# Chunked masked attention layer with normalisation, then a graph-attention layer

A Trainium2 kernel in Tile, and a series of changes to it. Each change is traced through the code, then its result is given.

`gnn_layer` walks 8 batches, 4 query blocks and 8 key chunks as 256 steps. `scores` issues TensorE matmuls, a VectorE clamp against the FP8 `limit` tiles and a ScalarE exponential, and `weigh` accumulates each chunk's context and sums in PSUM. Each chunk is scaled by the inverse of its sums, which travel through DRAM, and every chunk after a block's first is added into `acc` on GpSimd. `finish` projects, normalises, adds the residual and stores `x1`. Masks, statistics, projections and `finish` are Python generators in `aside`, stepped by `advance` and `drain`; their interleaving fixes program order, while the framework derives semaphores and slot waits. `gat_fast` then computes the second layer from `x1`, and `gat_layer` recomputes it when `verdict` is nonzero.

## The inputs

The reference program's inputs, by name, type and shape:

~~~text
x: float32 [8, 2048, 256]
adj: int32 [2048, 2048]
L0_gnn_Wq: float32 [256, 256]
L0_gnn_bq: float32 [256]
L0_gnn_Wk: float32 [256, 256]
L0_gnn_bk: float32 [256]
L0_gnn_Wv: float32 [256, 256]
L0_gnn_bv: float32 [256]
L0_gnn_Wo: float32 [256, 256]
L0_gnn_bo: float32 [256]
L0_gnn_gamma: float32 [256]
L0_gnn_beta: float32 [256]
L1_gnn_W: float32 [256, 256]
L1_gnn_a: float32 [128]
~~~

## The kernel

This version passes the check below.

~~~python
from contextlib import ExitStack
import concourse.bass as bass
import concourse.tile as tile
from concourse import mybir
from concourse.masks import make_identity
from concourse._compat import with_exitstack
F32 = mybir.dt.float32
BF16 = mybir.dt.bfloat16
I32 = mybir.dt.int32
FP8 = mybir.dt.float8e5
AF = mybir.ActivationFunctionType
ALU = mybir.AluOpType
PSUM = bass.MemoryType.PSUM
P = 128
EPS = 1e-5
GONE = -float(2**53)
NEG_MAX = -3.0e38
EDGE = 80.0
FULL = 57344.0
SHIFT = 30.0
def bcast(ap, axis, n):
    ap = ap.unsqueeze(axis)
    shape = list(ap.shape)
    shape[axis] = n
    return ap.broadcast_to(shape)
def mean_rstd(nc, small, mv, n, tag):
    rstd = small.tile([P, n], F32, tag=tag, name=tag)
    nc.vector.tensor_scalar(rstd, mv[:, :, 1], EPS, None, ALU.add)
    nc.scalar.activation(rstd, rstd, AF.Sqrt)
    nc.vector.reciprocal(rstd, rstd)
    return rstd
def row_stats(nc, small, mv, row):
    st = small.tile([P, 6], F32, tag="st", name="st")
    nc.vector.bn_stats(st, row)
    nc.vector.bn_aggr(mv, st)
@with_exitstack
def gnn_layer(ctx, tc, x, adj, Wq, bq, Wk, bk, Wv, bv, Wo, bo, gamma, beta, x1, ident, dram):
    nc = tc.nc
    B, N, F = x.shape
    H = 4
    DH = F // H
    QB = 512
    NQB = N // QB
    NKT = N // P
    NCH = N // 256
    NT = QB // P
    FC = F // P
    const = ctx.enter_context(tc.tile_pool(name="g_const", bufs=1))
    rows = ctx.enter_context(tc.tile_pool(name="g_rows", bufs=6))
    work = ctx.enter_context(tc.tile_pool(name="g_work", bufs=2))
    small = ctx.enter_context(tc.tile_pool(name="g_small", bufs=4))
    ps_big = ctx.enter_context(tc.tile_pool(name="g_ps_big", bufs=2, space=PSUM))
    ps_one = ctx.enter_context(tc.tile_pool(name="g_ps_one", bufs=1, space=PSUM))
    def aux(dtype=F32):
        n = 512 if dtype == F32 else 1024
        return ps_one.tile([P, n], dtype, tag="aux", name="aux")
    identb = const.tile([P, P], BF16, tag="identb", name="identb")
    nc.vector.tensor_copy(identb, ident)
    ones = const.tile([P, 32], F32, tag="ones", name="ones")
    nc.vector.memset(ones, 1.0)
    ones3 = const.tile([3, P], BF16, tag="ones3", name="ones3")
    nc.vector.memset(ones3, 1.0)
    def load_x(b, blk):
        xb = rows.tile([P, NT, F], F32, tag="x", name="x", bufs=3)
        nc.sync.dma_start(
            xb, x[b, blk * QB : (blk + 1) * QB, :].rearrange("(t p) f -> p t f", p=P)
        )
        return xb
    stats = {}
    def statistics(b):
        mv = small.tile([P, NKT, 2], F32, tag="mv", name="mv", bufs=2)
        for blk in range(NQB):
            xb = load_x(b, blk)
            for t in range(NT):
                row_stats(nc, small, mv[:, blk * NT + t, :], xb[:, t, :])
                if t % 2:
                    yield
        rstd = small.tile([P, NKT], F32, tag="rstd", name="rstd", bufs=3)
        nc.vector.tensor_scalar(rstd, mv[:, :, 1], EPS, None, ALU.add)
        nc.scalar.activation(rstd, rstd, AF.Sqrt)
        nc.vector.reciprocal(rstd, rstd)
        off = small.tile([P, NKT], F32, tag="off", name="off", bufs=3)
        nc.vector.scalar_tensor_tensor(off, mv[:, :, 0], -1.0, rstd, ALU.mult, ALU.mult)
        stats[b] = rstd, off
        yield
    wT = {}
    for name, w in (("q", Wq), ("k", Wk), ("v", Wv), ("o", Wo)):
        raw = work.tile([P, FC, F], F32, tag="o", name="w_raw")
        nc.sync.dma_start(raw, w.rearrange("(c p) f -> p c f", p=P))
        if name == "o":
            got = work.tile([P, FC, F], F32, tag="o", name="w_halves")
            for oc in range(FC):
                nc.vector.tensor_copy(
                    got[:, oc, :].rearrange("p (s h d) -> p h s d", s=2, h=H),
                    raw[:, oc, :].rearrange("p (h s d) -> p h s d", s=2, h=H),
                )
            raw = got
        ps = aux().rearrange("p (c f) -> p c f", c=2)
        for oc in range(FC):
            for ic in range(FC):
                nc.tensor.transpose(
                    ps[:, ic, oc * P : (oc + 1) * P], raw[:, oc, ic * P : (ic + 1) * P], ident
                )
        wT[name] = const.tile([P, FC, F], F32, tag=f"w{name}", name=f"w{name}")
        nc.scalar.copy(wT[name], ps)
    bcol = {}
    for name, v in (("q", bq), ("k", bk)):
        bcol[name] = const.tile([P, FC], F32, tag=f"b{name}", name=f"b{name}")
        nc.sync.dma_start(bcol[name], v.rearrange("(c p) -> p c", p=P))
    brow = {}
    for name, v in (("v", bv), ("gamma", gamma), ("beta", beta)):
        brow[name] = const.tile([P, F], F32, tag=f"r{name}", name=f"r{name}")
        nc.sync.dma_start(brow[name], v.partition_broadcast(P))
    rest = work.tile([1, F], F32, tag="o", name="bo")
    nc.sync.dma_start(rest, bo.unsqueeze(0))
    bo_parts = work.tile([1, 3, F], BF16, tag="o", name="bo_parts")
    for k in range(3):
        nc.vector.tensor_copy(bo_parts[:, k, :], rest)
        if k < 2:
            nc.vector.tensor_tensor(rest, rest, bo_parts[:, k, :], ALU.subtract)
    bo3 = const.tile([3, F], BF16, tag="bo3", name="bo3")
    nc.sync.dma_start(bo3, bo_parts)
    limit = [
        const.tile([P, NKT, QB], FP8, tag=f"limit{qb}", name=f"limit{qb}") for qb in range(NQB)
    ]
    made = []
    def make_limit(qb):
        for t in range(NT):
            q0 = qb * QB + t * P
            for half in range(2):
                a = rows.tile([P, 1024], I32, tag="E", name="adj_in", bufs=8)
                nc.sync.dma_start(a, adj[q0 : q0 + P, half * 1024 : (half + 1) * 1024])
                m = work.tile([P, 1024], BF16, tag="o", name="mask_in")
                nc.vector.tensor_scalar(m, a, 0.0, 2.0 * EDGE, ALU.not_equal, ALU.mult)
                ps = aux(BF16).rearrange("p (k q) -> p k q", q=P)
                for k in range(8):
                    nc.tensor.transpose(ps[:, k, :], m[:, k * P : (k + 1) * P], identb)
                nc.scalar.activation(
                    limit[qb][:, half * 8 : (half + 1) * 8, t * P : (t + 1) * P],
                    ps, AF.Copy, bias=-EDGE, saturate=False,
                )
                if (t, half) == (NT - 1, 1):
                    made.append(qb)
                yield
    def project(b, qs, ks, vs):
        rstd, off = stats[b]
        for blk in range(NQB):
            while b and here[0] < ((b - 1) * NQB + (NQB - 1 if blk > 1 else blk)) * NCH + 2 * blk - 2:
                yield False
            xb = load_x(b, blk)
            hT = work.tile([P, FC, QB], F32, tag="hT", name="hT")
            for two in range(NT // 2):
                ps = aux().rearrange("p (t c r) -> p c t r", t=2, c=FC)
                for u in range(2):
                    t = 2 * two + u
                    n = blk * NT + t
                    h = work.tile([P, F], F32, tag="h", name="h")
                    nc.scalar.activation(
                        h, xb[:, t, :], AF.Relu, scale=rstd[:, n : n + 1], bias=off[:, n : n + 1]
                    )
                    for c in range(FC):
                        nc.tensor.transpose(
                            ps[:, c, u, :], h[:, c * P : (c + 1) * P], ident
                        )
                nc.scalar.copy(
                    hT[:, :, two * 256 : (two + 1) * 256].rearrange("p c (t r) -> p c t r", t=2), ps
                )
                yield
            for name, to in (("q", qs), ("k", ks)):
                r = rows.tile(
                    [P, FC, QB], F32, tag=name, name=f"{name}T", bufs=5 if name == "q" else 6
                )
                for oc in range(FC):
                    ps = aux()
                    for ic in range(FC):
                        nc.tensor.matmul(
                            ps,
                            wT[name][:, ic, oc * P : (oc + 1) * P],
                            hT[:, ic, :],
                            start=(ic == 0),
                            stop=(ic == FC - 1),
                        )
                    nc.scalar.activation(
                        r[:, oc, :], ps, AF.Identity, bias=bcol[name][:, oc : oc + 1]
                    )
                    if oc == FC - 1:
                        to.append(r)
                    yield
            r = rows.tile([P, NT, F], F32, tag="v", name="v")
            for two in range(NT // 2):
                ps = aux().rearrange("p (t f) -> p t f", t=2)
                for u in range(2):
                    t = 2 * two + u
                    for ic in range(FC):
                        nc.tensor.matmul(
                            ps[:, u, :],
                            hT[:, ic, t * P : (t + 1) * P],
                            wT["v"][:, ic, :],
                            start=(ic == 0),
                            stop=(ic == FC - 1),
                        )
                nc.vector.tensor_tensor(
                    r[:, 2 * two : 2 * two + 2, :], ps, bcast(brow["v"], 1, 2), ALU.add
                )
                if two == 1:
                    vs.append(r)
                yield
    def scores(qb, kt, hp, qs, ks):
        ps = ps_big.tile([P, 2, QB], F32, tag="big", name="big")
        for hh in range(2):
            own = slice(hh * DH, (hh + 1) * DH)
            nc.tensor.matmul(
                ps[:, hh, :],
                ks[kt // NT][own, hp, (kt % NT) * P : (kt % NT + 1) * P],
                qs[qb][own, hp, :],
                start=True,
                stop=True,
            )
        e = rows.tile([P, 2, QB], F32, tag="E", name="E", bufs=8)
        nc.vector.scalar_tensor_tensor(
            e, ps, -EDGE, bcast(limit[qb][:, kt, :], 1, 2), ALU.max, ALU.min
        )
        nc.scalar.activation(e, e, AF.Exp, scale=0.125)
        return e
    def weigh(kt, es, vs, both, sums, first):
        for part in range(3):
            for h in range(H):
                mine = slice(h * DH + 32 * part, h * DH + 32 * part + 32)
                at = slice(32 * h, 32 * h + 32)
                nc.tensor.matmul(
                    both[at, part, :] if part < 2 else sums[at, :],
                    vs[kt // NT][:, kt % NT, mine] if part < 2 else ones,
                    es[h // 2][:, h % 2, :],
                    start=first,
                    stop=not first,
                )
    def evacuate(both, sums):
        c = work.tile([P, 2, QB], F32, tag="c", name="c", bufs=3)
        nc.scalar.copy(c, both)
        s = work.tile([P, QB], F32, tag="s", name="s")
        nc.scalar.copy(s, sums)
        held = dram.tile([H, QB], F32, tag="sums", name="sums", bufs=3)
        nc.sync.dma_start(held, s[0:P:32, :])
        got = small.tile([P, 16], F32, tag="sum", name="sum")
        nc.sync.dma_start(got, held.rearrange("h (j i) -> (h j) i", i=16))
        return c, got
    def invert(got):
        nc.vector.reciprocal(got, got)
        held = dram.tile([H, QB], F32, tag="inv", name="inv", bufs=3)
        nc.sync.dma_start(held.rearrange("h (j i) -> (h j) i", i=16), got)
        r = work.tile([P, QB], F32, tag="r", name="r")
        for h in range(H):
            nc.sync.dma_start(r[32 * h : 32 * h + 32, :], held[h, :].partition_broadcast(32))
        return r
    def accumulate(acc, c, r, first):
        nc.vector.tensor_tensor(acc if first else c, c, bcast(r, 1, 2), ALU.mult)
        if not first:
            nc.gpsimd.tensor_tensor(acc, acc, c, ALU.add)
    def finish(b, qb, acc):
        rstd, off = stats[b]
        xb = load_x(b, qb)
        o = work.tile([P, NT, F], F32, tag="o", name="o")
        mv2 = small.tile([P, NT, 2], F32, tag="mv2", name="mv2", bufs=2)
        for two in range(NT // 2):
            ps = aux().rearrange("p (t f) -> p t f", t=2)
            for u in range(2):
                t = 2 * two + u
                n = qb * NT + t
                for part in range(2):
                    nc.tensor.matmul(
                        ps[:, u, :],
                        acc[:, part, t * P : (t + 1) * P],
                        wT["o"][:, part, :],
                        start=(part == 0),
                        stop=False,
                    )
                nc.tensor.matmul(ps[:, u, :], ones3, bo3, start=False, stop=True)
                nc.scalar.activation(
                    o[:, t, :], xb[:, t, :], AF.Relu, scale=rstd[:, n : n + 1], bias=off[:, n : n + 1]
                )
            mine = o[:, 2 * two : 2 * two + 2, :]
            nc.vector.tensor_tensor(mine, mine, ps, ALU.add)
            yield
            for u in range(2):
                t = 2 * two + u
                row_stats(nc, small, mv2[:, t, :], o[:, t, :])
            yield
        rstd2 = mean_rstd(nc, small, mv2, NT, "rstd2")
        for t in range(NT):
            nc.vector.tensor_scalar(
                o[:, t, :], o[:, t, :], mv2[:, t, 0:1], rstd2[:, t : t + 1],
                ALU.subtract, ALU.mult,
            )
        nc.gpsimd.tensor_tensor(o, o, bcast(brow["gamma"], 1, NT), ALU.mult)
        nc.gpsimd.tensor_tensor(o, o, bcast(brow["beta"], 1, NT), ALU.add)
        nc.gpsimd.tensor_tensor(o, o, xb, ALU.add)
        nc.sync.dma_start(
            x1[b][qb * QB : (qb + 1) * QB, :].rearrange("(t p) f -> p t f", p=P), o
        )
        yield
    aside = []
    here = [0]
    def advance():
        for steps_of in list(aside):
            got = next(steps_of, aside)
            if got is None:
                return True
            if got is aside:
                aside.remove(steps_of)
        return False
    def drain(until=lambda: False):
        while not until() and advance():
            pass
    qkv = {}
    def batch(b):
        yield from statistics(b)
        qkv[b] = ([], [], [])
        yield from project(b, *qkv[b])
    steps = [(b, qb, c) for b in range(B) for qb in range(NQB) for c in range(NCH)]
    aside.append(make_limit(0))
    drain()
    aside.append(batch(0))
    accs = {}
    def prepared(step):
        b, qb, c = step
        drain(lambda: qb in made and b in qkv and len(qkv[b][1]) > c // 2)
        qs, ks, _ = qkv[b]
        for kt in (2 * c, 2 * c + 1):
            es = []
            for hp in range(2):
                es.append(scores(qb, kt, hp, qs, ks))
            yield es
    ready = list(prepared(steps[0]))
    evacuated, inverted = [], []
    for n in range(len(steps) + 2):
        coming = prepared(steps[n + 1]) if n + 1 < len(steps) else iter(())
        following = []
        here[0] = n
        if n < len(steps):
            b, qb, c = steps[n]
            if b == 0 and c == 0 and qb + 1 < NQB:
                aside.append(make_limit(qb + 1))
            if (qb, c) == (0, 2) and b + 1 < B:
                aside.append(batch(b + 1))
            drain(lambda: len(qkv[b][2]) > c // 2)
            both = ps_one.tile([P, 2, QB], F32, tag="both", name="both")
            sums = ps_one.tile([P, QB], F32, tag="sums", name="sums")
        for k in range(2):
            following += [e for e in (next(coming, None),) if e]
            if n < len(steps):
                weigh(2 * c + k, ready[k], qkv[b][2], both, sums, k == 0)
            if k == 1:
                if inverted:
                    (b0, qb0, c0), chunk, r = inverted.pop()
                    if c0 == 0:
                        accs[qb0] = work.tile([P, 2, QB], F32, tag="acc", name="acc")
                    accumulate(accs[qb0], chunk, r, c0 == 0)
                    if c0 == NCH - 1:
                        aside.insert(0, finish(b0, qb0, accs[qb0]))
                if evacuated:
                    step, chunk, got = evacuated.pop()
                    inverted.append((step, chunk, invert(got)))
                if n < len(steps):
                    evacuated.append((steps[n], *evacuate(both, sums)))
            advance()
        ready = following
    drain()
@with_exitstack
def gat_fast(ctx, tc, x1, adj, W, a, out, ident, dram, verdict):
    nc = tc.nc
    B, N, F = out.shape
    H = 4
    D = F // H
    BLK = 512
    NB = N // BLK
    NT = BLK // P
    NI = N // P
    FC = F // P
    const = ctx.enter_context(tc.tile_pool(name="f_const", bufs=1))
    rows = ctx.enter_context(tc.tile_pool(name="f_rows", bufs=6))
    work = ctx.enter_context(tc.tile_pool(name="f_work", bufs=2))
    small = ctx.enter_context(tc.tile_pool(name="f_small", bufs=2))
    ps_ctx = ctx.enter_context(tc.tile_pool(name="f_ps_ctx", bufs=1, space=PSUM))
    ps_pj = ctx.enter_context(tc.tile_pool(name="f_ps_pj", bufs=1, space=PSUM))
    def pj(dtype=F32):
        return ps_pj.tile([P, 1024 if dtype == F32 else 2048], dtype, tag="pj", name="pj")
    identb = const.tile([P, P], BF16, tag="identb", name="identb")
    nc.vector.tensor_copy(identb, ident)
    ones = const.tile([P, 32], F32, tag="ones", name="ones")
    nc.vector.memset(ones, 1.0)
    worst = const.tile([P, 2], F32, tag="worst", name="worst")
    nc.vector.memset(worst, 0.0)
    mask = const.tile([P, NI, N], FP8, tag="mask", name="mask")
    for i in range(NI):
        raw = rows.tile([P, N], I32, tag="e", name="adj_in")
        nc.sync.dma_start(raw, adj[i * P : (i + 1) * P, :])
        m = work.tile([P, N], BF16, tag="z", name="mask_in", bufs=1)
        nc.vector.tensor_scalar(m, raw, 0.0, None, ALU.is_gt)
        ps = pj(BF16).rearrange("p (k q) -> p k q", q=P)
        for k in range(NI):
            nc.tensor.transpose(ps[:, k, :], m[:, k * P : (k + 1) * P], identb)
        nc.scalar.activation(mask[:, :, i * P : (i + 1) * P], ps, AF.Copy, scale=FULL, saturate=False)
    w_sb = const.tile([P, FC, F], F32, tag="w", name="w")
    nc.sync.dma_start(w_sb, W.rearrange("(c p) f -> p c f", p=P))
    a_sb = const.tile([P, 2, D], F32, tag="a", name="a")
    nc.sync.dma_start(a_sb, a.rearrange("(s d) -> s d", s=2).partition_broadcast(P))
    wa = const.tile([P, FC, 64], F32, tag="wa", name="wa")
    nc.vector.memset(wa, 0.0)
    for ic in range(FC):
        for s in range(2):
            prod = small.tile([P, H, D], F32, tag="prod", name="prod")
            nc.vector.tensor_tensor(
                prod, w_sb[:, ic, :].rearrange("p (h d) -> p h d", h=H), bcast(a_sb[:, s, :], 1, H), ALU.mult
            )
            nc.vector.tensor_reduce(
                wa[:, ic, 32 * s : 32 * s + H], prod, mybir.AxisListType.X, ALU.add
            )
    def load_x(b):
        xs = []
        for blk in range(NB):
            xb = rows.tile([P, NT, F], F32, tag="x", name="x", bufs=4)
            nc.sync.dma_start(
                xb, x1[b][blk * BLK : (blk + 1) * BLK, :].rearrange("(t p) f -> p t f", p=P)
            )
            xs.append(xb)
        return xs
    def stats(xs):
        mv = small.tile([P, NI, 2], F32, tag="mv", name="mv")
        for n in range(NI):
            row_stats(nc, small, mv[:, n, :], xs[n // NT][:, n % NT, :])
        return mv, mean_rstd(nc, small, mv, NI, "rstd")
    def turn(blk, xs, mv, rstd):
        ps = pj().rearrange("p (c f) -> p c f", c=2)
        for t in range(NT):
            n = blk * NT + t
            h = work.tile([P, F], F32, tag="h", name="h")
            nc.vector.tensor_scalar(
                h, xs[blk][:, t, :], mv[:, n, 0:1], rstd[:, n : n + 1], ALU.subtract, ALU.mult
            )
            for c in range(FC):
                nc.tensor.transpose(
                    ps[:, c, t * P : (t + 1) * P], h[:, c * P : (c + 1) * P], ident
                )
        hT = work.tile([P, FC, BLK], F32, tag="hT", name="hT", bufs=1)
        nc.scalar.activation(hT, ps, AF.Relu)
        return hT
    def queries(hT):
        ps = pj().rearrange("p (t f) -> p t f", t=NT)
        for t in range(NT):
            for ic in range(FC):
                nc.tensor.matmul(
                    ps[:, t, :],
                    hT[:, ic, t * P : (t + 1) * P],
                    w_sb[:, ic, :],
                    start=(ic == 0),
                    stop=(ic == FC - 1),
                )
        qn = rows.tile([P, NT, F], F32, tag="qn", name="qn", bufs=8)
        nc.scalar.copy(qn, ps)
        return qn
    def terms(blk, hT, er):
        ps = pj()[:64, :BLK]
        for ic in range(FC):
            nc.tensor.matmul(
                ps, wa[:, ic, :], hT[:, ic, :], start=(ic == 0), stop=(ic == FC - 1)
            )
        nc.vector.tensor_copy(er[:, blk * BLK : (blk + 1) * BLK], ps)
    def spread(b, er):
        nc.vector.tensor_reduce(er[:, N : N + 1], er[:, :N], mybir.AxisListType.X, ALU.max)
        nc.vector.tensor_reduce(er[:, N + 1 : N + 2], er[:, :N], mybir.AxisListType.X, ALU.min)
        held = dram.tile([2 * H, N + 2], F32, tag=f"er{b}", name=f"er{b}")
        nc.sync.dma_start(held[:H, :], er[:H, :])
        nc.sync.dma_start(held[H:, :], er[32 : 32 + H, :])
        gm = small.tile([P, 2 * H, 2], F32, tag="gm", name="gm")
        nc.sync.dma_start(gm, held[:, N:].partition_broadcast(P))
        ps = pj().rearrange("p (n k) -> p n k", k=64)
        for n in range(NI):
            nc.tensor.transpose(ps[:, n, :], er[:, n * P : (n + 1) * P], ident[:64, :64])
        off = small.tile([P, H], F32, tag="off", name="off")
        nc.vector.tensor_scalar(off, gm[:, H:, 0], -0.2, -SHIFT, ALU.mult, ALU.add)
        up = small.tile([P, 2, H], F32, tag="up", name="up")
        nc.vector.tensor_tensor(up[:, 0, :], gm[:, :H, 0], gm[:, H:, 0], ALU.add)
        nc.vector.tensor_tensor(up[:, 1, :], gm[:, H:, 0], gm[:, H:, 1], ALU.subtract)
        nc.vector.tensor_scalar(up[:, 1, :], up[:, 1, :], 0.25, None, ALU.mult)
        most = small.tile([P, 1], F32, tag="most", name="most")
        nc.vector.tensor_reduce(most, up, mybir.AxisListType.XY, ALU.max)
        nc.vector.tensor_tensor(worst[:, 0:1], worst[:, 0:1], most, ALU.max)
        up_col = small.tile([P, NI, H], F32, tag="up_col", name="up_col")
        low_col = small.tile([P, NI, H], F32, tag="low_col", name="low_col")
        nc.vector.tensor_tensor(up_col, ps[:, :, 32 : 32 + H], bcast(off, 1, NI), ALU.add)
        nc.vector.scalar_tensor_tensor(
            low_col, ps[:, :, 32 : 32 + H], 0.2, bcast(off, 1, NI), ALU.mult, ALU.add
        )
        nc.scalar.activation(low_col, low_col, AF.Exp)
        return held, up_col, low_col
    def sources(held, hp):
        es = []
        for hh in range(2):
            e = rows.tile([P, N], F32, tag="es", name="es", bufs=4)
            nc.sync.dma_start(e, held[2 * hp + hh, :N].partition_broadcast(P))
            es.append(e)
        return es
    def weights(jt, hp, es, up_col, low_col):
        got = []
        for hh in range(2):
            h = 2 * hp + hh
            e = rows.tile([P, N], F32, tag="e", name="e")
            nc.scalar.activation(e, es[hh], AF.Exp, scale=0.8, bias=up_col[:, jt, h : h + 1])
            nc.vector.scalar_tensor_tensor(
                e, e, low_col[:, jt, h : h + 1], mask[:, jt, :], ALU.max, ALU.min
            )
            got.append(e)
        return got
    def weigh(jt, hp, es, qn, acc, den):
        first, last = jt == 0, jt == NI - 1
        for blk in range(NB):
            for q in range(4):
                nc.tensor.matmul(
                    acc[32 * q : 32 * q + 32, blk, :],
                    qn[jt // NT][:, jt % NT, hp * P + 32 * q : hp * P + 32 * q + 32],
                    es[q // 2][:, blk * BLK : (blk + 1) * BLK],
                    start=first,
                    stop=last,
                )
        for s in range(2):
            for q in range(4):
                blk = 2 * s + q % 2
                nc.tensor.matmul(
                    den[32 * q : 32 * q + 32, s, :],
                    ones,
                    es[q // 2][:, blk * BLK : (blk + 1) * BLK],
                    start=first,
                    stop=last,
                )
    def evacuate(acc, den):
        cT = work.tile([P, NB, BLK], F32, tag="cT", name="cT", bufs=1)
        dT = work.tile([P, 2, BLK], F32, tag="dT", name="dT", bufs=1)
        for blk in range(NB):
            nc.scalar.copy(cT[:, blk, :], acc[:, blk, :])
        for s in range(2):
            nc.vector.tensor_copy(dT[:, s, :], den[:, s, :])
        return cT, dT
    def inverse(dT):
        ps = pj().rearrange("p (s c q r) -> p s c q r", s=2, c=4, q=4)
        for s in range(2):
            for c in range(4):
                nc.tensor.transpose(
                    ps[:, s, c, :, :].rearrange("p q r -> p (q r)"), dT[:, s, c * P : (c + 1) * P], ident
                )
        r = small.tile([P, NI, 2], F32, tag="r", name="r")
        for s in range(2):
            for hh in range(2):
                nc.vector.reciprocal(
                    r.rearrange("p (s u c) h -> p s c u h", s=2, u=2)[:, s, :, :, hh],
                    ps[:, s, :, 2 * hh : 2 * hh + 2, 0],
                )
        most = small.tile([P, 1], F32, tag="most", name="most_r")
        nc.vector.tensor_reduce(most, r, mybir.AxisListType.XY, ALU.max)
        nc.vector.tensor_tensor(worst[:, 1:2], worst[:, 1:2], most, ALU.max)
        return r
    def half(to, blk, hp):
        mine = to[blk * BLK : (blk + 1) * BLK, hp * P : (hp + 1) * P]
        return mine.rearrange("(t p) f -> p t f", p=P)
    def finish(b, hp, two, cT, r):
        ps = pj().rearrange("p (n f) -> p n f", f=P)
        for n in range(8):
            nc.tensor.transpose(
                ps[:, n, :], cT[:, 2 * two + n // NT, (n % NT) * P : (n % NT + 1) * P], ident
            )
        xh = []
        for k in range(2):
            xh.append(work.tile([P, NT, P], F32, tag="xh", name="xh"))
            nc.sync.dma_start(xh[k], half(x1[b], 2 * two + k, hp))
        z = work.tile([P, 8, P], F32, tag="z", name="z", bufs=1)
        nc.vector.tensor_tensor(
            z.rearrange("p n (h d) -> p (n h) d", h=2),
            ps.rearrange("p n (h d) -> p (n h) d", h=2),
            bcast(r[:, 8 * two : 8 * two + 8, :].rearrange("p n h -> p (n h)"), 2, D),
            ALU.mult,
        )
        low = work.tile([P, 8, P], F32, tag="low", name="low", bufs=1)
        nc.scalar.activation(low, z, AF.Relu, scale=-1.0)
        nc.scalar.activation(low, low, AF.Exp, scale=-1.0)
        nc.vector.scalar_tensor_tensor(z, z, 0.0, low, ALU.max, ALU.add)
        for k in range(2):
            nc.vector.scalar_tensor_tensor(
                xh[k], z[:, k * NT : (k + 1) * NT, :], -1.0, xh[k], ALU.add, ALU.add
            )
            nc.sync.dma_start(half(out[b], 2 * two + k, hp), xh[k])
    def preparation(b, got):
        xs = load_x(b)
        mv, rstd = stats(xs)
        er = work.tile([64, N + 2], F32, tag="er", name="er", bufs=1)
        qn = []
        for blk in range(NB):
            hT = turn(blk, xs, mv, rstd)
            yield
            qn.append(queries(hT))
            yield
            terms(blk, hT, er)
            yield
        held, up_col, low_col = spread(b, er)
        got.append((qn, held, up_col, low_col))
        yield
    def ending(b, hp, acc, den):
        cT, dT = evacuate(acc, den)
        yield
        r = inverse(dT)
        yield
        for two in range(2):
            finish(b, hp, two, cT, r)
            yield
    got = []
    for _ in preparation(0, got):
        pass
    qn, held, up_col, low_col = got.pop()
    es = {0: sources(held, 0)}
    ready = weights(0, 0, es[0], up_col, low_col)
    end = iter(())
    for b in range(B):
        prepare = iter(())
        for hp in range(2):
            acc = ps_ctx.tile([P, NB, BLK], F32, tag="acc", name="acc")
            den = ps_ctx.tile([P, 2, BLK], F32, tag="den", name="den")
            for jt in range(NI):
                now = ready
                if hp == 0 and jt == 4:
                    es[1] = sources(held, 1)
                if hp == 0 and jt == 5 and b + 1 < B:
                    prepare = preparation(b + 1, got)
                if jt + 1 < NI:
                    ready = weights(jt + 1, hp, es[hp], up_col, low_col)
                elif hp == 0:
                    ready = weights(0, 1, es[1], up_col, low_col)
                else:
                    for _ in prepare:
                        pass
                    if got:
                        after = got.pop()
                        es = {0: sources(after[1], 0)}
                        ready = weights(0, 0, es[0], after[2], after[3])
                if next(end, end) is end:
                    next(prepare, None)
                weigh(jt, hp, now, qn, acc, den)
            for _ in end:
                pass
            end = ending(b, hp, acc, den)
            next(end)
        if b + 1 < B:
            qn, held, up_col, low_col = after
    for _ in end:
        pass
    bad = small.tile([P, 2], F32, tag="bad", name="bad")
    nc.vector.tensor_scalar(bad[:, 0:1], worst[:, 0:1], 50.0, None, ALU.is_gt)
    nc.vector.tensor_scalar(bad[:, 1:2], worst[:, 1:2], 1e35, None, ALU.is_gt)
    ps = pj()
    nc.tensor.matmul(ps[:1, :2], ones[:, 0:1], bad, start=True, stop=True)
    total = small.tile([1, 1], F32, tag="total", name="total")
    nc.vector.tensor_reduce(total, ps[:1, :2], mybir.AxisListType.X, ALU.add)
    nc.vector.tensor_scalar(verdict, total, 0.0, None, ALU.is_gt)
@with_exitstack
def gat_layer(ctx, tc, x1, adj, W, a, out, ident):
    nc = tc.nc
    B, N, F = out.shape
    H = 4
    D = F // H
    BLK = 512
    NB = N // BLK
    NT = BLK // P
    NI = N // P
    FC = F // P
    const = ctx.enter_context(tc.tile_pool(name="a_const", bufs=1))
    rows = ctx.enter_context(tc.tile_pool(name="a_rows", bufs=5))
    wide = ctx.enter_context(tc.tile_pool(name="a_wide", bufs=3))
    work = ctx.enter_context(tc.tile_pool(name="a_work", bufs=2))
    small = ctx.enter_context(tc.tile_pool(name="a_small", bufs=4))
    ps_big = ctx.enter_context(tc.tile_pool(name="a_ps_big", bufs=2, space=PSUM))
    ps_pj = ctx.enter_context(tc.tile_pool(name="a_ps_pj", bufs=1, space=PSUM))
    ps_o = ctx.enter_context(tc.tile_pool(name="a_ps_o", bufs=2, space=PSUM))
    def load_x(b, blk):
        xb = rows.tile([P, NT, F], F32, tag="x", name="x")
        nc.sync.dma_start(
            xb, x1[b][blk * BLK : (blk + 1) * BLK, :].rearrange("(t p) f -> p t f", p=P)
        )
        return xb
    first = [load_x(0, blk) for blk in range(NB)]
    w_sb = const.tile([P, FC, F], F32, tag="w", name="w")
    nc.sync.dma_start(w_sb, W.rearrange("(c p) f -> p c f", p=P))
    a_src = const.tile([P, 2], F32, tag="a_src", name="a_src")
    nc.vector.memset(a_src, 0.0)
    a_col = const.tile([P, 1], F32, tag="a_col", name="a_col")
    for hh in range(2):
        own = slice(hh * D, (hh + 1) * D)
        nc.sync.dma_start(a_src[own, hh : hh + 1], a[:D].unsqueeze(1))
        nc.sync.dma_start(a_col[own, :], a[D:].unsqueeze(1))
    a_dst = const.tile([P, P], F32, tag="a_dst", name="a_dst")
    nc.vector.tensor_copy(a_dst, a_col.broadcast_to([P, P]))
    mask = []
    for i in range(NI):
        raw = wide.tile([P, N], I32, tag="wide", name="adj_in")
        nc.sync.dma_start(raw, adj[i * P : (i + 1) * P, :])
        m = const.tile([P, N], BF16, tag=f"mask{i}", name=f"mask{i}")
        nc.vector.tensor_scalar(m, raw, 0.0, GONE, ALU.is_le, ALU.mult)
        mask.append(m)
    def pj():
        return ps_pj.tile([P, 1024], F32, tag="pj", name="pj")
    def project(xb):
        mv = small.tile([P, NT, 2], F32, tag="mv", name="mv", bufs=2)
        for t in range(NT):
            row_stats(nc, small, mv[:, t, :], xb[:, t, :])
        rstd = mean_rstd(nc, small, mv, NT, "rstd")
        ps = pj().rearrange("p (c f) -> p c f", c=2)
        for t in range(NT):
            h = work.tile([P, F], F32, tag="h", name="h")
            nc.vector.tensor_scalar(h, xb[:, t, :], mv[:, t, 0:1], 0.0, ALU.subtract, ALU.max)
            nc.scalar.activation(h, h, AF.Copy, scale=rstd[:, t : t + 1])
            for c in range(FC):
                nc.tensor.transpose(
                    ps[:, c, t * P : (t + 1) * P], h[:, c * P : (c + 1) * P], ident
                )
        hT = work.tile([P, FC, BLK], F32, tag="hT", name="hT", bufs=1)
        nc.scalar.copy(hT, ps)
        ps = pj().rearrange("p (t f) -> p t f", t=NT)
        for t in range(NT):
            for ic in range(FC):
                nc.tensor.matmul(
                    ps[:, t, :],
                    hT[:, ic, t * P : (t + 1) * P],
                    w_sb[:, ic, :],
                    start=(ic == 0),
                    stop=(ic == FC - 1),
                )
        qn = rows.tile([P, NT, F], F32, tag="qn", name="qn", bufs=7)
        nc.vector.tensor_copy(qn, ps)
        ps = pj().rearrange("p (c f) -> p c f", c=2)
        for oc in range(FC):
            for ic in range(FC):
                nc.tensor.matmul(
                    ps[:, oc, :],
                    w_sb[:, ic, oc * P : (oc + 1) * P],
                    hT[:, ic, :],
                    start=(ic == 0),
                    stop=(ic == FC - 1),
                )
        qT = rows.tile([P, FC, BLK], F32, tag="qT", name="qT", bufs=4)
        nc.scalar.copy(qT, ps)
        ps = pj()[:, : NT * H].rearrange("p (t h) -> p t h", h=H)
        for t in range(NT):
            for oc in range(FC):
                nc.tensor.matmul(
                    ps[:, t, 2 * oc : 2 * oc + 2],
                    qT[:, oc, t * P : (t + 1) * P],
                    a_src,
                    start=True,
                    stop=True,
                )
        es = small.tile([P, NT, H], F32, tag="es", name="es", bufs=8)
        nc.vector.tensor_scalar(es, ps, 0.8, None, ALU.mult)
        return xb, qn, qT, es
    def destinations(h, blocks):
        own = slice((h % 2) * D, (h % 2 + 1) * D)
        ed = work.tile([P, N], F32, tag="ed", name="ed")
        ed02 = work.tile([P, N], F32, tag="ed02", name="ed02")
        for two in range(NB // 2):
            ps = pj()
            for k in range(2):
                nc.tensor.matmul(
                    ps[:, k * BLK : (k + 1) * BLK],
                    a_dst[own, :],
                    blocks[2 * two + k][2][own, h // 2, :],
                    start=True,
                    stop=True,
                )
            cols = slice(two * 1024, (two + 1) * 1024)
            nc.vector.tensor_copy(ed[:, cols], ps)
            nc.scalar.activation(ed02[:, cols], ps, AF.Copy, scale=0.2)
        return ed, ed02
    def attend(h, i, ed, ed02, blocks):
        es = blocks[i // NT][3]
        e = wide.tile([P, N], F32, tag="wide", name="e")
        nc.vector.scalar_tensor_tensor(
            e, ed, es[:, i % NT, h : h + 1], ed02, ALU.add, ALU.max
        )
        top = small.tile([P, 1], F32, tag="top", name="top")
        nc.vector.tensor_tensor_reduce(
            e, e, mask[i], 1.0, NEG_MAX, ALU.add, ALU.max, top
        )
        nc.vector.tensor_scalar(top, top, -1.0, None, ALU.mult)
        return e, top
    def exponentials(e, top):
        den = small.tile([P, 1], F32, tag="den", name="den")
        nc.scalar.activation(e, e, AF.Exp, bias=top, accum_out=den)
        return den
    def turn(e):
        eT = []
        for half in range(2):
            ps = ps_big.tile([P, 8, P], F32, tag="eT", name="eT_ps")
            for k in range(8):
                j = half * 8 + k
                nc.tensor.transpose(ps[:, k, :], e[:, j * P : (j + 1) * P], ident)
            t = wide.tile([P, 8, P], F32, tag="eT", name="eT")
            nc.scalar.copy(t, ps)
            eT.append(t)
        return eT
    def weigh(h, eT, blocks):
        ps = ps_o.tile([P, D], F32, tag="o", name="o_ps")
        for j in range(NI):
            nc.tensor.matmul(
                ps,
                eT[j // 8][:, j % 8, :],
                blocks[j // NT][1][:, j % NT, h * D : (h + 1) * D],
                start=(j == 0),
                stop=(j == NI - 1),
            )
        return ps
    def finish(b, h, i, ps, den, blocks):
        r = small.tile([P, 1], F32, tag="r", name="r")
        nc.vector.reciprocal(r, den)
        lo = small.tile([P, D], F32, tag="lo", name="lo", bufs=2)
        hi = small.tile([P, D], F32, tag="hi", name="hi", bufs=2)
        nc.vector.tensor_scalar(lo, ps, r, 0.0, ALU.mult, ALU.min)
        nc.vector.tensor_scalar(hi, ps, r, 0.0, ALU.mult, ALU.max)
        nc.scalar.activation(lo, lo, AF.Exp)
        nc.gpsimd.tensor_scalar(lo, lo, -1.0, None, ALU.add)
        nc.gpsimd.tensor_tensor(hi, hi, lo, ALU.add)
        xb = blocks[i // NT][0]
        mine = xb[:, i % NT, h * D : (h + 1) * D]
        nc.gpsimd.tensor_tensor(mine, mine, hi, ALU.add)
        if h == H - 1 and i % NT == NT - 1:
            blk = i // NT
            nc.gpsimd.dma_start(
                out[b, blk * BLK : (blk + 1) * BLK, :].rearrange("(t p) f -> p t f", p=P), xb
            )
    blocks = [project(xb) for xb in first]
    steps = [(h, i) for h in range(H) for i in range(NI)]
    last = len(steps) - 1
    for b in range(B):
        eds = {0: destinations(0, blocks)}
        e, top = attend(*steps[0], *eds[0], blocks)
        den = exponentials(e, top)
        weighed = None
        following = []
        for n, (h, i) in enumerate(steps):
            if n < last:
                h1, i1 = steps[n + 1]
                e1, top1 = attend(h1, i1, *eds[h1], blocks)
            eT = turn(e)
            if n < last:
                den1 = exponentials(e1, top1)
            if n:
                finish(b, *steps[n - 1], *weighed, blocks)
            weighed = weigh(h, eT, blocks), den
            if i == NI // 2 and h + 1 < H:
                eds[h + 1] = destinations(h + 1, blocks)
            if h == H - 1 and i in (5, 9, 13) and b + 1 < B:
                following.append(project(load_x(b + 1, len(following))))
            e, den = e1, den1
        finish(b, *steps[last], *weighed, blocks)
        if b + 1 < B:
            following.append(project(load_x(b + 1, len(following))))
        blocks = following
@with_exitstack
def adj_preln_kernel(
    ctx: ExitStack,
    tc: tile.TileContext,
    x, adj, Wq, bq, Wk, bk, Wv, bv, Wo, bo, gamma, beta, W, a, out,
):
    nc = tc.nc
    B, N, F = x.shape
    const = ctx.enter_context(tc.tile_pool(name="const", bufs=1))
    dram = ctx.enter_context(tc.tile_pool(name="dram", bufs=1, space=bass.MemoryType.DRAM))
    ident = const.tile([P, P], F32, tag="ident", name="ident")
    make_identity(nc, ident)
    x1 = [dram.tile([N, F], F32, tag=f"x1_{b}", name=f"x1_{b}") for b in range(B)]
    gnn_layer(tc, x, adj, Wq, bq, Wk, bk, Wv, bv, Wo, bo, gamma, beta, x1, ident, dram)
    verdict = const.tile([1, 1], I32, tag="verdict", name="verdict")
    gat_fast(tc, x1, adj, W, a, out, ident, dram, verdict)
    with tc.If(nc.values_load(verdict, min_val=0, max_val=1) != 0):
        gat_layer(tc, x1, adj, W, a, out, ident)
_INS = [
    "x", "adj", "L0_gnn_Wq", "L0_gnn_bq", "L0_gnn_Wk", "L0_gnn_bk", "L0_gnn_Wv", "L0_gnn_bv",
    "L0_gnn_Wo", "L0_gnn_bo", "L0_gnn_gamma", "L0_gnn_beta", "L1_gnn_W", "L1_gnn_a",
]
_OUTS = [((8, 2048, 256), "float32")]
def kernel(**inputs):
    import numpy as _np
    import concourse.bacc as _bacc
    import concourse.tile as _tile
    from concourse import mybir as _mybir
    from concourse.bass_utils import run_bass_kernel_spmd as _run
    nc = _bacc.Bacc("TRN2", target_bir_lowering=False, num_devices=1)
    arrays, args = {}, []
    for name in _INS:
        v = _np.ascontiguousarray(inputs[name])
        arrays[f"in_{name}_dram"] = v
        args.append(
            nc.dram_tensor(
                f"in_{name}_dram", v.shape, _mybir.dt.from_np(v.dtype), kind="ExternalInput"
            ).ap()
        )
    for i, (shape, dtype) in enumerate(_OUTS):
        dt = _mybir.dt.from_np(_np.dtype(dtype))
        args.append(nc.dram_tensor(f"out_{i}_dram", shape, dt, kind="ExternalOutput").ap())
    with _tile.TileContext(nc) as tc:
        adj_preln_kernel(tc, *args)
    r = _run(nc, [arrays], core_ids=[0])
    got = tuple(r.results[0][f"out_{i}_dram"] for i in range(len(_OUTS)))
    return got[0]
~~~

## The check

Each version is built for the chip and then run in the instruction-level simulator with its race detector on. The run must end, and the outputs must be finite and agree with the reference within bounds. A version can fail by a data race (a PSUM bank conflict among them), a semaphore race, a deadlock, NaN or inf, wrong values, a read of memory that it has not written, or a refusal by the build. The simulator fills memory that was never written with NaN and refuses most reads of bytes that still belong to an earlier tile. Tile gives a tile its slot at its first write; tiles of one tag take their slots in the order in which the code first writes them, while other ready work may be reordered; a deadlock over slots is found when the kernel is built.

## Change 1, to the kernel above

~~~diff
--- before.py
+++ after.py
@@ -292,22 +292,26 @@
                 ALU.subtract, ALU.mult,
             )
         nc.gpsimd.tensor_tensor(o, o, bcast(brow["gamma"], 1, NT), ALU.mult)
+        yield True
         nc.gpsimd.tensor_tensor(o, o, bcast(brow["beta"], 1, NT), ALU.add)
+        yield True
         nc.gpsimd.tensor_tensor(o, o, xb, ALU.add)
-        nc.sync.dma_start(
+        nc.gpsimd.dma_start(
             x1[b][qb * QB : (qb + 1) * QB, :].rearrange("(t p) f -> p t f", p=P), o
         )
-        yield
+        yield True
     aside = []
     here = [0]
     def advance():
+        moved = False
         for steps_of in list(aside):
             got = next(steps_of, aside)
-            if got is None:
-                return True
             if got is aside:
                 aside.remove(steps_of)
-        return False
+            moved = moved or got is not False
+            if got is None:
+                break
+        return moved
     def drain(until=lambda: False):
         while not until() and advance():
             pass
~~~

`finish` now yields `True` between its closing `nc.gpsimd` operations and stores `x1` from the gpsimd queue, while `advance` keeps stepping through `aside` until some generator yields `None`. Two things are to be checked: whether the `o` and `x` slots that `finish` holds across the new yields leave every other first write of those tags a slot, and whether `drain` stops only when `until` holds or nothing can move.

`finish` yields `None` four times and `True` three times, so eight `next` calls exhaust it. It sits at index 0 and every `advance` steps it first. A new one arrives only at `c0 == NCH - 1`, every 8 steps or 16 calls, so one is alive at a time. At the yields after gamma and beta it holds one of two `o` slots and one of three `x` slots. The loop then breaks at the next `None`, so at most two foreign steps intervene. A `mask_in` is read by eight transposes inside its own step and uses the other `o` slot. At most one batch `x` tile has reads still to be issued, so the third slot serves the next load.

`moved` stays False only when every generator yields `False` or `aside` is empty; `None`, `True` and the end sentinel all set it. Only the pacing loop in `project` yields `False`. Its largest bound for batch b is 32(b-1)+28, while batch b is first needed at `here[0]` = 32b-1. The pacing is open by then, so each `drain` runs until its condition holds.

Verdict: it passes the check.

Result: the version passed the check.

## Change 2, to the kernel above

~~~diff
--- before.py
+++ after.py
@@ -148,7 +148,7 @@
             while b and here[0] < ((b - 1) * NQB + (NQB - 1 if blk > 1 else blk)) * NCH + 2 * blk - 2:
                 yield False
             xb = load_x(b, blk)
-            hT = work.tile([P, FC, QB], F32, tag="hT", name="hT")
+            hT = work.tile([P, FC, QB], F32, tag="hT", name="hT", bufs=1)
             for two in range(NT // 2):
                 ps = aux().rearrange("p (t c r) -> p c t r", t=2, c=FC)
                 for u in range(2):
~~~

The `hT` tile in `project` gets one slot in place of the two that the `work` pool gives by default. Two things are to be checked: whether each block's last matmul from `hT` can finish without waiting on the next block's first copy into `hT`, and whether no second `project` generator writes an `hT` while another still has reads of its own to issue.

Each block in `project` takes eight `aux` tiles in order: two for the transposes, two each for q and k, two for v. The tag `aux` has one slot in `ps_one`. The last reads of `hT` are the v matmuls of `two == 1`, whose `aux` tile is emptied by the VectorE add into `r`. The next block's first transposes take a later `aux` tile, so they start only after that add has read the v result, when those matmuls are complete. The next `nc.scalar.copy` into `hT` reads those transposes. The v matmuls therefore stand ahead in both slot queues and wait on nothing from the next block.

`batch(b + 1)` enters `aside` at `(qb, c) == (0, 2)`, step 32b+2, behind `batch(b)`. The last pacing bound of `batch(b)` is 32(b-1)+28 = 32b-4, already passed, and batch 0 has no pacing. From then on `batch(b)` yields only `None`, at which `advance` returns. `batch(b + 1)` gets its first step after `batch(b)` has ended, with every `hT` read of `batch(b)` issued.

Verdict: it passes the check.

Result: the version passed the check.

## Change 3, on top of change 2

~~~diff
--- before.py
+++ after.py
@@ -237,7 +237,7 @@
     def evacuate(both, sums):
         c = work.tile([P, 2, QB], F32, tag="c", name="c", bufs=3)
         nc.scalar.copy(c, both)
-        s = work.tile([P, QB], F32, tag="s", name="s")
+        s = work.tile([P, QB], F32, tag="s", name="s", bufs=1)
         nc.scalar.copy(s, sums)
         held = dram.tile([H, QB], F32, tag="sums", name="sums", bufs=3)
         nc.sync.dma_start(held, s[0:P:32, :])
@@ -325,11 +325,17 @@
         b, qb, c = step
         drain(lambda: qb in made and b in qkv and len(qkv[b][1]) > c // 2)
         qs, ks, _ = qkv[b]
+        tiles = []
         for kt in (2 * c, 2 * c + 1):
-            es = []
-            for hp in range(2):
-                es.append(scores(qb, kt, hp, qs, ks))
-            yield es
+            tiles.append([scores(qb, kt, hp, qs, ks) for hp in range(2)])
+            if len(tiles) < 2:
+                yield tiles[0]
+        for hp in range(2):
+            both = work.tile([P, 2, QB], F32, tag=f"add{hp}", name=f"add{hp}", bufs=1)
+            nc.gpsimd.tensor_tensor(both, tiles[0][hp], tiles[1][hp], ALU.add)
+            tiles.append(both)
+        yield tiles[1]
+        yield tiles[2:]
     ready = list(prepared(steps[0]))
     evacuated, inverted = [], []
     for n in range(len(steps) + 2):
~~~

The `s` tile drops to one slot, and `prepared` adds each step's two key tiles on GpSimd into `add0` and `add1`, yielding these sums as a third item. Two things are to be checked: whether the pools of `gnn_layer` fit in an SBUF partition with `add0` and `add1`, and whether every `E` slot is released once both `weigh` and the new add have read it, with no circular wait.

Per partition `g_const` takes about 44.2 KiB, of which the four `limit` tiles are 32. `g_rows` holds 3+8+5+6+6 = 28 tiles of 4 KiB, or 112. `g_work` holds `o` 8, `hT` 4, `h` 2, `c` 12, `s` 2, `r` 4, `acc` 8 and the two sums 8, together 48. `g_small` takes 1.2 and the outer `const` 0.5. The total is about 205.9 KiB, and the Trainium skill's page "SBUF — State Buffer" leaves about 208 usable, so the pools fit.

When the second key tile of step n+1 is scored, `E` tiles with readers still to be issued are two from step n, two from the first key tile and the two new ones: 6 of 8 slots. An `adj_in` is read inside its own step. The adds follow at once, before that step's `weigh`, and need only those four exponentials. The loop never fetches the third item, and nothing reads the first step's, so `add0` and `add1` have no reader and free their slots when written. Every `E` tile's readers depend on earlier work only, so no circle forms. The one `s` slot is read only by the DMA that `evacuate` issues right after the copy, so it frees as well.

Verdict: it passes the check.

Result: the version passed the check.

## Change 4, on top of change 3

~~~diff
--- before.py
+++ after.py
@@ -222,18 +222,22 @@
         )
         nc.scalar.activation(e, e, AF.Exp, scale=0.125)
         return e
-    def weigh(kt, es, vs, both, sums, first):
-        for part in range(3):
+    def weigh(kt, es, vs, both, first):
+        for part in range(2):
             for h in range(H):
                 mine = slice(h * DH + 32 * part, h * DH + 32 * part + 32)
-                at = slice(32 * h, 32 * h + 32)
                 nc.tensor.matmul(
-                    both[at, part, :] if part < 2 else sums[at, :],
-                    vs[kt // NT][:, kt % NT, mine] if part < 2 else ones,
+                    both[32 * h : 32 * h + 32, part, :],
+                    vs[kt // NT][:, kt % NT, mine],
                     es[h // 2][:, h % 2, :],
                     start=first,
                     stop=not first,
                 )
+    def add_up(es, sums):
+        for h in range(H):
+            nc.tensor.matmul(
+                sums[32 * h : 32 * h + 32, :], ones, es[h // 2][:, h % 2, :], start=True, stop=True
+            )
     def evacuate(both, sums):
         c = work.tile([P, 2, QB], F32, tag="c", name="c", bufs=3)
         nc.scalar.copy(c, both)
@@ -354,7 +358,9 @@
         for k in range(2):
             following += [e for e in (next(coming, None),) if e]
             if n < len(steps):
-                weigh(2 * c + k, ready[k], qkv[b][2], both, sums, k == 0)
+                weigh(2 * c + k, ready[k], qkv[b][2], both, k == 0)
+                if k == 1:
+                    add_up(ready[2], sums)
             if k == 1:
                 if inverted:
                     (b0, qb0, c0), chunk, r = inverted.pop()
@@ -369,7 +375,7 @@
                 if n < len(steps):
                     evacuated.append((steps[n], *evacuate(both, sums)))
             advance()
-        ready = following
+        ready = following + list(coming)
     drain()
 @with_exitstack
 def gat_fast(ctx, tc, x1, adj, W, a, out, ident, dram, verdict):
~~~

The softmax sums now come from `add_up`, one matmul per head over the `add0` and `add1` tiles, and `ready` also takes the last item of `coming`. Two things are to be checked: whether the single slots of `add0` and `add1` keep a step's sums until its `add_up` has read them, without a deadlock, and whether `ready[2]` covers both key tiles of the step whose `sums` is evacuated.

In iteration n at `k == 1`, `next(coming, None)` issues the GpSimd adds of step n+1 before `add_up(ready[2], sums)` of step n. The new `add0` needs the one slot that step n's `add0` holds until `add_up` has read it, so the add waits. `add_up` of step n needs its own `add0` and `add1`, already issued before iteration n, and the `sums` slot, freed by step n-1's `evacuate`. None of these needs an add of step n+1. TensorE work for step n can go ahead, the slot is released and the add follows.

`prepared` leaves `tiles` as two key-tile lists and then two sums. Two items are fetched in the loop, and `list(coming)` supplies `tiles[2:]` as `ready[2]`; the first step's `list(prepared(steps[0]))` has the same three. Each sum adds key tiles 2c and 2c+1, so one ones-matmul covers all 256 keys. Per the Trainium skill's page "PSUM — Partial Sum Buffer", a group's first matmul clears `has_written` bits only in its bank's written quadrants. Four heads write four separate quadrants, filling all 128 partitions before `evacuate` reads them.

Verdict: it passes the check.

Result: the version passed the check.

## Change 5, to the kernel above

~~~diff
--- before.py
+++ after.py
@@ -123,7 +123,6 @@
     limit = [
         const.tile([P, NKT, QB], FP8, tag=f"limit{qb}", name=f"limit{qb}") for qb in range(NQB)
     ]
-    made = []
     def make_limit(qb):
         for t in range(NT):
             q0 = qb * QB + t * P
@@ -139,8 +138,6 @@
                     limit[qb][:, half * 8 : (half + 1) * 8, t * P : (t + 1) * P],
                     ps, AF.Copy, bias=-EDGE, saturate=False,
                 )
-                if (t, half) == (NT - 1, 1):
-                    made.append(qb)
                 yield
     def project(b, qs, ks, vs):
         rstd, off = stats[b]
@@ -301,12 +298,11 @@
     aside = []
     here = [0]
     def advance():
-        for steps_of in list(aside):
-            got = next(steps_of, aside)
-            if got is None:
-                return True
-            if got is aside:
-                aside.remove(steps_of)
+        while aside:
+            got = next(aside[0], aside)
+            if got is not aside:
+                return got is None
+            aside.pop(0)
         return False
     def drain(until=lambda: False):
         while not until() and advance():
@@ -323,7 +319,7 @@
     accs = {}
     def prepared(step):
         b, qb, c = step
-        drain(lambda: qb in made and b in qkv and len(qkv[b][1]) > c // 2)
+        drain(lambda: b in qkv and len(qkv[b][1]) > c // 2)
         qs, ks, _ = qkv[b]
         for kt in (2 * c, 2 * c + 1):
             es = []
~~~

The list `made` is removed along with the wait on it in `prepared`, and `advance` now steps only the head of `aside`, moving on when that generator ends. Two things are to be checked: whether `make_limit(qb)` has run to its end before `scores` first reads `limit[qb]`, and whether `drain` still reaches the needed `qkv` blocks when the head of `aside` yields `False`.

`make_limit(1)` is appended at n = 0 behind `batch(0)`, and `advance` steps only `aside[0]`. `batch(0)` yields 9 times in `statistics` and 8 times in each of four blocks, 41 in all. Preparing step 0 uses 15 and the `drain` on `qkv[b][2]` at n = 0 two more. The drains and the two `advance()` calls per step bring the count to 25 after n = 1, 33 after n = 3 and 41 after n = 5. At n = 6 the first call pops `batch(0)` and runs one step of `make_limit(1)`; the second runs another.

At n = 7 `prepared` takes step (0, 1, 0). Its condition already holds, since `qkv[0][1]` has four blocks, so `drain` does nothing. `scores` then reads `limit[qb][:, kt, :]` with qb 1 and kt 0, all 512 columns. Two of eight mask steps have written columns 0–127; columns 128–511 of `limit1` are not yet written.

A `False` head does end `drain`, but batch b's pacing opens by step 32b-4, before 32b-1, so the `qkv` blocks are reached. The clamp reads an unwritten mask.

Verdict: it reads memory that it has not written, or goes out of bounds.

Result: the version read memory that it had not written, or went out of bounds.

~~~text
RuntimeError: Attempt to read data for sbuf tensor limit1_157 (id: 28) accessed memory that's partially uninitialized
~~~

## Change 6, to the kernel above

~~~diff
--- before.py
+++ after.py
@@ -139,8 +139,6 @@
                     limit[qb][:, half * 8 : (half + 1) * 8, t * P : (t + 1) * P],
                     ps, AF.Copy, bias=-EDGE, saturate=False,
                 )
-                if (t, half) == (NT - 1, 1):
-                    made.append(qb)
                 yield
     def project(b, qs, ks, vs):
         rstd, off = stats[b]
~~~

The only append to `made` is removed from `make_limit`, while `prepared` still tests `qb in made` in the condition it passes to `drain`. Two things are to be checked: whether each `drain` ends with `limit[qb]` and the needed `qkv` blocks written, and whether the `E`, `q`, `k` and `v` slots suffice for all the work that `drain` then issues ahead of `weigh`.

`made` stays empty, so `qb in made` is always false and each `drain` in `prepared` runs until `advance` returns False: every generator has ended or yields `False`. `make_limit(qb)` never yields `False`. `make_limit(0)` is drained before the loop; for qb above 0 it is appended at step 8(qb-1) and runs to its end in that iteration's `drain`, before step 8qb is prepared. Batch b's last pacing bound is 32(b-1)+28 = 32b-4, so all its blocks exist before the first need at 32b-1. Batch 0 is unpaced and completes at the first `drain` in `prepared`.

During a `drain` four `E` tiles of step n await `weigh`; four slots remain, and each `adj_in` is read in its own step. Pacing still bounds the blocks. Counted from 32(b-1), block 1 may start at 8, when the old `q` block 0 was last read in step 7. Block 2 waits for 26, after old `k` and `v` block 0 were last read in step 25. Block 3 waits for 28, after step 27 read block 1. The 5 `q`, 6 `k` and 6 `v` slots are thus reused only after their readers were issued.

Verdict: it passes the check.

Result: the version passed the check.

## Change 7, to the kernel above

~~~diff
--- before.py
+++ after.py
@@ -284,8 +284,13 @@
             for u in range(2):
                 t = 2 * two + u
                 row_stats(nc, small, mv2[:, t, :], o[:, t, :])
-            yield
-        rstd2 = mean_rstd(nc, small, mv2, NT, "rstd2")
+            if two == 0:
+                yield True
+        rstd2 = small.tile([P, NT], F32, tag="rstd2", name="rstd2")
+        nc.vector.tensor_scalar(rstd2, mv2[:, :, 1], EPS, None, ALU.add)
+        nc.scalar.activation(rstd2, rstd2, AF.Sqrt)
+        yield True
+        nc.vector.reciprocal(rstd2, rstd2)
         for t in range(NT):
             nc.vector.tensor_scalar(
                 o[:, t, :], o[:, t, :], mv2[:, t, 0:1], rstd2[:, t : t + 1],
@@ -294,17 +299,19 @@
         nc.gpsimd.tensor_tensor(o, o, bcast(brow["gamma"], 1, NT), ALU.mult)
         nc.gpsimd.tensor_tensor(o, o, bcast(brow["beta"], 1, NT), ALU.add)
         nc.gpsimd.tensor_tensor(o, o, xb, ALU.add)
-        nc.sync.dma_start(
+        nc.gpsimd.dma_start(
             x1[b][qb * QB : (qb + 1) * QB, :].rearrange("(t p) f -> p t f", p=P), o
         )
-        yield
+        yield True
     aside = []
     here = [0]
-    def advance():
+    def advance(light=True):
         for steps_of in list(aside):
             got = next(steps_of, aside)
-            if got is None:
+            if got is None or got and not light:
                 return True
+            if got is True:
+                return advance(False) or True
             if got is aside:
                 aside.remove(steps_of)
         return False
~~~

`finish` yields `True` at lighter points, splits its `rstd2` computation around one and stores `x1` from the gpsimd queue, while `advance` takes a second step after a `True`. Two things are to be checked: whether `advance` tells the sentinel `aside` from `True`, so that ended generators leave and `drain` terminates, and whether `o`, `xb`, `mv2` and `rstd2` stay valid across the changed yields.

`finish` is at index 0 and yields `None`, `True`, `None`, `True`, `True`. The first `advance` returns at `None`. The second meets `True` and calls `advance(False)`, which walks `aside` from its head, steps `finish` again and returns at `None`. The third meets `True` after `AF.Sqrt`, and the inner call reaches the `True` after the store, where `got and not light` returns. The fourth, with `light` true, gets the sentinel: `got is True` fails for a list, `got is aside` holds, and the generator is removed. The inner call sees only `finish` in these two places, so a truthy sentinel never reaches it. Each returned True marks a real step, so `drain` terminates.

No other generator is stepped between the first step of `finish` and its store, so no `mask_in` or batch `x` is issued in between. The main loop uses none of `o`, `x`, `mv2` or `rstd2`. All four `mv2` columns are written before `rstd2` reads them, and the reciprocal follows the square root as its reader. Four calls suffice against 16 before the next `finish`, so all four tiles stay valid.

Verdict: it passes the check.

Result: the version passed the check.
